# A change to a kernel

A Trainium2 kernel in Tile for eight cores. Each change is traced through the code before it is run; then its result is given, and at the end why.

## The inputs

From the reference program:

~~~python
kernel_name = 'mk_conv_preact_d2_conv_nchw256_0dce19'
~~~

The reference program's inputs, by name, type and shape, before any split over the cores:

~~~text
x: bfloat16 [16, 256, 64, 64]
L0_conv_W_qkv: bfloat16 [384, 256]
L0_conv_W_out: bfloat16 [256, 128]
L0_conv_b_out: bfloat16 [256]
L0_conv_g_norm: bfloat16 [256]
L0_conv_g_out: bfloat16 [256]
L1_conv_w_qkv: bfloat16 [768, 256]
L1_conv_w_dw: bfloat16 [768, 1, 5, 5]
L1_conv_w_pw: bfloat16 [96, 8, 8]
L1_conv_w_proj: bfloat16 [256, 512]
L1_conv_bn_gamma: bfloat16 [256]
L1_conv_bn_beta: bfloat16 [256]
L1_conv_bn_mean: bfloat16 [256]
L1_conv_bn_var: bfloat16 [256]
~~~

## The kernel

This version passes the check below. Parts that the changes do not touch are left out, as marked.

~~~python
import contextlib
import ml_dtypes
import numpy as np
import concourse.bass as bass
import concourse.tile as tile
from concourse import mybir
from concourse.libnrt import ArmIdentity
from concourse.kernels.custom_comms.operand import get_peer_info
DT = mybir.dt
BF = DT.bfloat16
F32 = DT.float32
AF = mybir.ActivationFunctionType
ALU = mybir.AluOpType
AX = mybir.AxisListType
POOL = mybir.EngineType.Pool
CORES = ("core_a", "core_b", "hbm")
GROUPS = [list(range(8))]
NIMG = 2
OUT_CHUNKS = 4
OUT_PX = 4096 // OUT_CHUNKS
STAGE = 546
FIRST_STORES = 8
def input_shard_spec():
    return {
        "x": (CORES, None, None, None),
        "L1_conv_w_dw": (CORES, None, None, None),
        "L1_conv_w_pw": (CORES, None, None),
    }
def _tap_selection():
    s = np.zeros((100, 2, 88, 32), np.float32)
    for half in range(2):
        for q in range(88):
            if q < 24:
                r, yo, xo = q // 8, (q % 8) // 4, q % 4
            else:
                r, yo, xo = (q - 24) // 16, (q - 24) % 16 // 4, q % 4
            for ys in range(2):
                for xs in range(4):
                    ky, kx = 2 * r + ys - yo, 4 * half + xs - xo
                    if 0 <= ky < 5 and 0 <= kx < 5:
                        for c in range(4):
                            s[c * 25 + ky * 5 + kx, half, q, c * 8 + ys * 4 + xs] = 1.0
    return s
def _block_mask(n):
    i = np.arange(128) // n
    return (i[:, None] == i[None, :]).astype(np.float32)
class Kernel:
    def __init__(self, tc, ins, outs):
        self.tc, self.nc, self.ins, self.out = tc, tc.nc, ins, outs[0]
        self.flip = 0
    def act(self, out, in_, func=AF.Copy, **kw):
        return self.nc.scalar.activation(out, in_, func, **kw)
    def evict_biased(self, out, in_, bias):
        self.flip ^= 1
        if self.flip:
            self.act(out, in_, AF.Identity, bias=bias)
        else:
            self.nc.vector.tensor_scalar(out, in_, bias, None, ALU.add)
    def transpose(self, out, in_):
        k = in_.shape[0]
        self.nc.tensor.transpose(out, in_, self.ident[0:k, 0:k])
    def column(self, pool, name, n):
        nc = self.nc
        t = pool.tile([128, n], BF, name=f"{name}_b")
        nc.scalar.dma_start(out=t[:], in_=self.ins[name][:].rearrange("(b p) -> p b", p=128))
        f = self.const.tile([128, n], F32, name=f"{name}_f")
        nc.vector.tensor_copy(f[:], t[:])
        return f
    def table(self, name, array, dtype=BF, pool=None, queue=None):
        nc = self.nc
        array = array.astype(ml_dtypes.bfloat16 if dtype == BF else np.float32)
        t = (pool or self.const).tile(list(array.shape), dtype, name=name)
        (queue or nc.scalar).dma_start(out=t[:], in_=nc.inline_tensor(array, name=name + "_src")[:, :])
        return t
    def constants(self):
        nc, const = self.nc, self.const
        self.ident = self.table("ident", np.eye(128))
        self.mean8 = self.table("mean8", _block_mask(8) / 8.0, F32)
        self.ones = const.tile([128, 128], BF, name="ones")
        nc.vector.memset(self.ones[:], 1.0)
        self.eps = const.tile([128, 3], F32, name="eps")
        for i, e in enumerate((1e-5, 1e-12, 1e-15)):
            nc.vector.memset(self.eps[:, i : i + 1], e)
    def late_constants(self):
        self.mask32 = self.table("mask32", _block_mask(32) * 32.0**-0.5, F32)
        self.mask8 = self.table("mask8", _block_mask(8), F32)
        xs = np.arange(128) % 4
        self.edge = self.table("edge", np.where(np.arange(128) < 64, xs >= 2, xs < 2)[:, None], F32)
    def rsqrt(self, out, in_, eps_col, tmp):
        self.act(tmp, in_, AF.Ln, bias=self.eps[:, eps_col : eps_col + 1])
        self.act(out, tmp, AF.Exp, scale=-0.5)
    def conv_weights(self, setup):
        nc, tc, ins = self.nc, self.tc, self.ins
        dw = setup.tile([12, 200], BF, name="dw")
        nc.scalar.dma_start(out=dw[:], in_=ins["L1_conv_w_dw"][:, :, :, :].rearrange("(g c) u a b -> g (c u a b)", g=12))
        pw = setup.tile([96, 8], BF, name="pw")
        nc.scalar.dma_start(out=pw[:], in_=ins["L1_conv_w_pw"][:, :, :].rearrange("g o c -> (g o) c"))
        rep = self.table("rep", np.tile(np.repeat(np.eye(8), 8, 1), (1, 2)), pool=setup)
        sel = self.table("sel", _tap_selection().reshape(100, 5632), pool=setup)
        sel = sel[:].rearrange("k (a b c) -> k a b c", a=2, b=88)
        dwT = setup.tile([100, 2, 12], BF, name="dwT")
        for hf in range(2):
            pt = self.ps_a.tile([128, 1024], BF, name="psa")
            self.transpose(pt[0:100, 0:12], dw[:, 100 * hf : 100 * hf + 100])
            nc.vector.tensor_copy(dwT[:, hf, :], pt[0:100, 0:12])
        pwT = setup.tile([8, 96], BF, name="pwT")
        pt = self.ps_a.tile([128, 1024], BF, name="psa")
        self.transpose(pt[0:8, 0:96], pw[:])
        nc.vector.tensor_copy(pwT[:], pt[0:8, 0:96])
        pr = self.ps_b.tile([128, 512], F32, name="psb")
        nc.tensor.matmul(pr[:, 0:96], rep[:], pwT[:], start=True, stop=True)
        pwr = setup.tile([128, 12, 8], BF, name="pwr")
        nc.vector.tensor_copy(pwr[:], pr[:, 0:96].rearrange("p (g o) -> p g o", g=12))
        ps = self.ps_a.tile([128, 512], F32, name="psa")
        taps = dwT[:].rearrange("k f (h t) -> k f t h", t=3)
        for q in range(88):
            for half in range(2):
                for hf in range(2):
                    rows = ps[64 * half + 32 * hf : 64 * half + 32 * hf + 32]
                    if q < 24:
                        o, i = rows[:, 8 * q : 8 * q + 8], taps[:, hf, 1:3, :]
                    else:
                        o, i = rows[:, 96 + 4 * q : 100 + 4 * q], taps[:, hf, 0, :]
                    nc.tensor.matmul(o, sel[:, half, q, :], i, start=True, stop=True, tile_position=(0, 64 * half + 32 * hf))
        bkv = setup.tile([128, 2, 4, 24], BF, name="bkv")
        nc.vector.tensor_copy(bkv[:], ps[:, 0:192].rearrange("p (q t h) -> p t h q", t=2, h=4))
        bq = setup.tile([128, 4, 64], BF, name="bq")
        nc.vector.tensor_copy(bq[:], ps[:, 192:448].rearrange("p (q h) -> p h q", h=4))
        wl = setup.tile([128, 3584], BF, name="wl")
        pwv = pwr[:].rearrange("p (h t) o -> p t h o", t=3)
        for t in range(3):
            for h in range(4):
                if t:
                    at = 768 * (t - 1) + 192 * h
                    o = wl[:, at : at + 192].rearrange("p (q o) -> p q o", o=8)
                    i0 = bkv[:, t - 1, h, :].unsqueeze(2).to_broadcast([128, 24, 8])
                    i1 = pwv[:, t, h, :].unsqueeze(1).to_broadcast([128, 24, 8])
                else:
                    o = wl[:, 1536 + 512 * h : 2048 + 512 * h].rearrange("p (r o x) -> p r o x", r=4, o=8)
                    i0 = bq[:, h, :].rearrange("p (r x) -> p r x", r=4).unsqueeze(2).to_broadcast([128, 4, 8, 16])
                    i1 = pwv[:, t, h, :].unsqueeze(1).unsqueeze(3).to_broadcast([128, 4, 8, 16])
                nc.vector.tensor_tensor(o, i0, i1, ALU.mult)
        self.wd = self.dram.tile([128, 8, 3584], BF, name="wd")
        gather = contextlib.ExitStack()
        cc = gather.enter_context(tc.collective(replica_groups=GROUPS, shared_outs=[self.wd[:]], sems=1))
        inc = cc.remote_dma_broadcast_einops(
            self.wd[:], wl[:], remote_sem=cc.sems[0], repeat="R p f -> S p R f"
        )
        def finish():
            cc.wait_inc(cc.sems[0], inc, acquire=[self.wd[:]])
            gather.close()
        return finish
    def weights0(self, setup):
        nc, ins, const, V = self.nc, self.ins, self.const, self.nc.vector
        self.w0 = const.tile([128, 2, 384], BF, name="w0")
        nat = setup.tile([128, 3, 256], BF, name="nat0")
        nc.sync.dma_start(out=nat[:], in_=ins["L0_conv_W_qkv"][:, :].rearrange("(b p) c -> p b c", p=128))
        g_norm = self.column(setup, "L0_conv_g_norm", 2)
        gn16 = const.tile([128, 2], F32, name="gn16")
        V.tensor_scalar(gn16[:], g_norm[:], 16.0, None, ALU.mult)
        for cb in range(2):
            pt = self.ps_a.tile([128, 1024], BF, name="psa")
            for b in range(3):
                self.transpose(pt[:, 128 * b : 128 * b + 128], nat[:, b, 128 * cb : 128 * cb + 128])
            V.tensor_scalar(self.w0[:, cb, :], pt[:, 0:384], gn16[:, cb : cb + 1], None, ALU.mult)
        g_out = self.column(setup, "L0_conv_g_out", 2)
        b_out = self.column(setup, "L0_conv_b_out", 2)
        self.g16 = const.tile([128, 2], F32, name="g16")
        V.tensor_scalar(self.g16[:], g_out[:], 16.0, None, ALU.mult)
        self.b_out = b_out
        self.bg = const.tile([128, 2], F32, name="bg")
        V.tensor_tensor(self.bg[:], b_out[:], self.g16[:], ALU.mult)
        self.wo = const.tile([128, 256], BF, name="wo")
        nat = setup.tile([128, 2, 128], BF, name="nat1")
        nc.sync.dma_start(out=nat[:], in_=ins["L0_conv_W_out"][:, :].rearrange("(b p) c -> p b c", p=128))
        pt = self.ps_a.tile([128, 1024], BF, name="psa")
        for b in range(2):
            self.transpose(pt[:, 128 * b : 128 * b + 128], nat[:, b, :])
        V.tensor_copy(self.wo[:], pt[:, 0:256])
    def weights1(self, setup):
        nc, ins, const, V = self.nc, self.ins, self.const, self.nc.vector
        gamma = self.column(setup, "L1_conv_bn_gamma", 2)
        beta = self.column(setup, "L1_conv_bn_beta", 2)
        mean = self.column(setup, "L1_conv_bn_mean", 2)
        var = self.column(setup, "L1_conv_bn_var", 2)
        tmp = const.tile([128, 2], F32, name="bntmp")
        inv = const.tile([128, 2], F32, name="bninv")
        self.rsqrt(inv[:], var[:], 0, tmp[:])
        V.tensor_tensor(inv[:], inv[:], gamma[:], ALU.mult)
        self.bnb = const.tile([128, 2], F32, name="bnb")
        V.tensor_tensor(tmp[:], mean[:], inv[:], ALU.mult)
        V.tensor_tensor(self.bnb[:], beta[:], tmp[:], ALU.subtract)
        self.w1 = const.tile([128, 2, 3, 2, 128], BF, name="w1")
        nat = setup.tile([128, 6, 256], BF, name="nat2")
        nc.sync.dma_start(out=nat[:], in_=ins["L1_conv_w_qkv"][:, :].rearrange("(b p) c -> p b c", p=128))
        for cb in range(2):
            pt = self.ps_a.tile([128, 1024], BF, name="psa")
# ... lines 198 to 202 left out
        self.wp = const.tile([128, 4, 256], BF, name="wp")
        nat = setup.tile([128, 2, 512], BF, name="nat3")
# ... lines 205 to 207 left out
        pt = self.ps_a.tile([128, 1024], BF, name="psa")
        for blk in range(4):
# ... lines 210 to 213 left out
    def group_norm(self, src, ring, spare=None):
        nc, V = self.nc, self.nc.vector
        st = self.small.tile([128, 2, 8, 6], F32, name="bnst" + ring)
        mv = self.small.tile([128, 2, 2], F32, name="bnmv" + ring)
        sq = self.small.tile([128, 2], F32, name="gnsq" + ring)
        n = 2 if spare is None else 1
        for cb in range(n):
            for c in range(8):
                V.bn_stats(st[:, cb, c, :], src[:, cb, 512 * c : 512 * c + 512])
            V.bn_aggr(mv[:, cb, :], st[:, cb, :, :])
        V.tensor_tensor(sq[:, 0:n], mv[:, 0:n, 0], mv[:, 0:n, 0], ALU.mult)
        V.tensor_tensor(mv[:, 0:n, 1], mv[:, 0:n, 1], sq[:, 0:n], ALU.add)
        if spare is not None:
            sums = self.small.tile([128, 2, 2], F32, name="gnsums")
            for half in range(2):
                xh = src[:, 1, 2048 * half : 2048 * half + 2048]
                self.act(spare[:, 0:2048], xh, AF.Copy, accum_out=sums[:, half, 0:1])
                self.act(spare[:, 2048:4096], xh, AF.Square, accum_out=sums[:, half, 1:2])
            V.tensor_tensor(mv[:, 1, :], sums[:, 0, :], sums[:, 1, :], ALU.add)
            V.tensor_scalar(mv[:, 1, :], mv[:, 1, :], 1.0 / 4096, None, ALU.mult)
        ps = (self.ps_b if ring == "psb" else self.ps_a).tile([128, 512], F32, name=ring)
        nc.tensor.matmul(ps[:, 0:4], self.mean8[:], mv[:].rearrange("p a b -> p (a b)"), start=True, stop=True)
        g = self.small.tile([128, 2, 2], F32, name="gng" + ring)
        V.tensor_copy(g[:].rearrange("p a b -> p (a b)"), ps[:, 0:4])
        V.tensor_tensor(sq[:], g[:, :, 0], g[:, :, 0], ALU.mult)
        V.tensor_tensor(sq[:], g[:, :, 1], sq[:], ALU.subtract)
        V.tensor_scalar(sq[:], sq[:], 0.0, None, ALU.max)
        rstd = self.small.tile([128, 2], F32, name="gnrstd" + ring)
        nb = self.small.tile([128, 2], F32, name="gnnb" + ring)
        tmp = self.small.tile([128, 2], F32, name="gntmp" + ring)
        self.rsqrt(rstd[:], sq[:], 0, tmp[:])
        V.tensor_tensor(nb[:], g[:, :, 0], rstd[:], ALU.mult)
        V.tensor_scalar(nb[:], nb[:], -1.0, None, ALU.mult)
        return rstd, nb
    def load(self, img, X):
        nc = self.nc
        xin = self.ins["x"][img].rearrange("(cb p) h w -> p cb (h w)", p=128)
        for cb in range(2):
            for k in range(2):
                nc.sync.dma_start(out=X[:, cb, 2048 * k : 2048 * k + 2048], in_=xin[:, cb, 2048 * k : 2048 * k + 2048])
    def sum_squares(self, ps, t0, sq):
        for k in range(4):
            for cb in range(2):
                self.nc.tensor.matmul(
                    ps[:, t0 + k : t0 + k + 1],
                    sq[:, cb, 128 * k : 128 * k + 128],
                    self.ones[:, 0:1],
                    start=cb == 0,
                    stop=cb == 1,
                )
    def layer0(self, img, X):
        nc, V, T = self.nc, self.nc.vector, self.nc.tensor
        xin = self.ins["x"][img].rearrange("(cb p) h w -> p cb (h w)", p=128)
        qT = self.l0.tile([128, 4096], BF, name="qT")
# ... lines 268 to 272 left out
        ssq = self.ps_q.tile([128, 512], F32, name="psq")
        lnq = self.small.tile([128, 32], F32, name="lnq")
        iv = self.small.tile([128, 32], F32, name="ivq", bufs=2)
        for c in range(8):
            xc = X[:, :, 512 * c : 512 * c + 512]
            sq = self.l0.tile([128, 2, 512], BF, name="sq", bufs=2)
# ... lines 279 to 284 left out
        KV = self.l0.tile([128, 32, 258], BF, name="KV")
        V.memset(KV[:, :, 256:258], 1.0)
        for t4 in range(8):
            psq = self.ps_q.tile([128, 512], F32, name="psq")
            for pr in range(2):
                ps = self.ps_b.tile([128, 512], F32, name="psb")
# ... lines 291 to 299 left out
            mx = self.small.tile([128, 16], F32, name="qmx", bufs=2)
            V.tensor_reduce(mx[:], qv, AX.X, ALU.max)
            qs = self.l0.tile([128, 512], F32, name="qs")[:].rearrange("p (a b) -> p a b", b=32)
            V.tensor_tensor(qs, qv, mx[:].unsqueeze(2).to_broadcast([128, 16, 32]), ALU.subtract)
            eq = self.l0.tile([128, 512], BF, name="eq", bufs=2)[:].rearrange("p (a b) -> p a b", b=32)
# ... lines 305 to 312 left out
            sm = self.small.tile([128, 16], F32, name="qsum", bufs=2)
            V.tensor_reduce(sm[:], eq, AX.X, ALU.add)
            rs = self.small.tile([128, 16], F32, name="qrec", bufs=2)
            V.reciprocal(rs[:], sm[:])
            nc.gpsimd.tensor_tensor(eq, eq, rs[:].unsqueeze(2).to_broadcast([128, 16, 32]), ALU.mult)
            pt = self.ps_b.tile([128, 1024], BF, name="psb")
# ... lines 319 to 321 left out
        K = KV[:, :, 0:128]
        mt = self.l0.tile([128, 8, 128], BF, name="sq", bufs=2)
# ... lines 324 to 330 left out
        pt = self.ps_b.tile([128, 1024], BF, name="psb")
        self.transpose(pt[:, 0:128], mt[:, 0, :])
        km = self.small.tile([128, 1], F32, name="km")
        V.tensor_reduce(km[:], pt[:, 0:128], AX.X, ALU.max)
        dg = self.small.tile([128, 128], BF, name="kdiag")
        V.tensor_scalar(dg[:], self.ident[:], km[:, 0:1], None, ALU.mult)
        ps = self.ps_b.tile([128, 512], F32, name="psb")
        T.matmul(ps[:, 0:128], self.ones[:], dg[:], start=True, stop=True)
        mb = self.small.tile([128, 128], BF, name="kmb")
# ... lines 340 to 342 left out
        ctx = self.ps_q.tile([128, 512], F32, name="psq")
        for t in range(32):
            T.matmul(ctx[:, 0:129], KV[:, t, 0:128], KV[:, t, 128:257], start=t == 0, stop=t == 31)
        rd = self.small.tile([128, 1], F32, name="krec")
        V.reciprocal(rd[:], ctx[:, 128:129])
        cn = self.small.tile([128, 128], BF, name="ctxn")
        V.scalar_tensor_tensor(cn[:], ctx[:, 0:128], rd[:, 0:1], self.mask32[:], ALU.mult, ALU.mult)
        pt = self.ps_b.tile([128, 1024], BF, name="psb")
        self.transpose(pt[:, 0:128], cn[:])
        ct = self.small.tile([128, 128], BF, name="ctxT")
        V.tensor_copy(ct[:], pt[:, 0:128])
        ps = self.ps_b.tile([128, 512], F32, name="psb")
        T.matmul(ps[:, 0:256], ct[:], self.wo[:], start=True, stop=True)
        Mt = self.small.tile([128, 256], BF, name="Mt")
        V.tensor_copy(Mt[:], ps[:, 0:256])
        for c in range(8):
            sl = slice(512 * c, 512 * c + 512)
            xr = self.l0.tile([128, 2, 512], BF, name="xr", bufs=2)
            nc.sync.dma_start(out=xr[:], in_=xin[:, :, sl])
            og = self.l0.tile([128, 2, 512], BF, name="og", bufs=2)
            s2 = self.l0.tile([128, 2, 512], BF, name="sq", bufs=2)
            for ob in range(2):
                ps = self.ps_b.tile([128, 512], F32, name="psb")
                T.matmul(ps[:], Mt[:, 128 * ob : 128 * ob + 128], qT[:, sl], start=True, stop=True)
                self.act(s2[:, ob, :], ps[:], AF.Square, bias=self.b_out[:, ob : ob + 1])
                V.tensor_scalar(og[:, ob, :], ps[:], self.g16[:, ob : ob + 1], self.bg[:, ob : ob + 1], ALU.mult, ALU.add)
            ssq = self.ps_q.tile([128, 512], F32, name="psq")
            self.sum_squares(ssq, 0, s2)
            ln = self.small.tile([128, 4], F32, name="lno", bufs=2)
            iv = self.small.tile([128, 4], BF, name="ivo", bufs=2)
            self.rsqrt(iv[:], ssq[:, 0:4], 1, ln[:])
            ps = self.ps_b.tile([128, 512], F32, name="psb")
            for k in range(4):
                T.matmul(
                    ps[:, 128 * k : 128 * k + 128],
                    iv[:, k : k + 1].to_broadcast([128, 128]),
                    self.ident[:],
                    start=True,
                    stop=True,
                )
            ivb = self.l0.tile([128, 512], BF, name="eq", bufs=2)
            self.act(ivb[:], ps[:])
            for ob in range(2):
                V.tensor_tensor(og[:, ob, :], og[:, ob, :], ivb[:], ALU.mult)
                (V, nc.gpsimd)[ob].tensor_tensor(X[:, ob, sl], og[:, ob, :], xr[:, ob, :], ALU.add)
    def kv_weights(self, blk, Tk, Tv):
        nc, V, T = self.nc, self.nc.vector, self.nc.tensor
        acc = self.ps_c.tile([128, 512], F32, name="acc")
        for i in range(32):
            T.matmul(acc[:, 0:129], Tk[:, i, :], Tv[:, i, 0:129], start=i == 0, stop=i == 31)
        kv = self.small.tile([128, 128], BF, name="kvB")
        V.tensor_tensor(kv[:], acc[:, 0:128], self.mask8[:], ALU.mult)
        ks = self.small.tile([128, 1], F32, name="ksum")
        V.tensor_copy(ks[:], acc[:, 128:129])
        D = self.small.tile([128, 128], BF, name=f"D{blk}")
        V.tensor_scalar(D[:], self.mask8[:], ks[:, 0:1], None, ALU.mult)
        pt = self.ps_a.tile([128, 1024], BF, name="psa")
        self.transpose(pt[:, 0:128], kv[:])
        kt = self.small.tile([128, 128], BF, name="kvT")
        V.tensor_copy(kt[:], pt[:, 0:128])
        ps = self.ps_a.tile([128, 512], F32, name="psa")
        T.matmul(ps[:, 0:256], kt[:], self.wp[:, blk, :], start=True, stop=True)
        Fw = self.small.tile([128, 256], BF, name=f"F{blk}")
        V.tensor_copy(Fw[:], ps[:, 0:256])
        self.D[blk], self.F[blk] = D, Fw
    def normalise_q(self, blk):
        nc, V, T = self.nc, self.nc.vector, self.nc.tensor
        q = self.Q[blk]
        for c in range(8):
            sl = slice(512 * c, 512 * c + 512)
            ps = self.ps_a.tile([128, 512], F32, name="psa")
            T.matmul(ps[:], self.D[blk][:], q[:, sl], start=True, stop=True)
            self.act(ps[:], ps[:], AF.Ln, bias=self.eps[:, 2:3])
            r = self.l1.tile([128, 512], BF, name="r1", bufs=2)
            self.act(r[:], ps[:], AF.Exp, scale=-1.0)
            V.tensor_tensor(q[:, sl], q[:, sl], r[:], ALU.mult)
    def project(self, X, t, u):
        nc, T = self.nc, self.nc.tensor
        st = self.st[self.st_turn]
        self.st_turn ^= 1
        xv = X[:].rearrange("p cb (i y j x) -> p cb y x i j", i=32, y=2, j=16, x=4)
        for y in range(2):
            for x in range(4):
                ps = self.ps_a.tile([128, 512], F32, name="psa")
                for cb in range(2):
                    T.matmul(ps[:], self.w1n[:, cb, t, u, :], xv[:, cb, y, x], start=cb == 0, stop=cb == 1)
                ph, base = self.phase(y, x)
                self.evict_biased(st[:, ph, base : base + 512], ps[:], self.qkvb[:, 2 * t + u : 2 * t + u + 1])
        return st
    def phase(self, y, x):
        return 4 * y + (x + 2) % 4, 17 if x >= 2 else 16
    def pixel_major(self, st, dst, relu):
        for y in range(2):
            for xp in range(2):
                pt = self.ps_a.tile([128, 1024], BF, name="psa")
                for k in range(8):
                    ph, base = self.phase(y, 2 * xp + k // 4)
                    lo = base + 128 * (k % 4)
                    self.transpose(pt[:, 128 * k : 128 * k + 128], st[:, ph, lo : lo + 128])
                n = 8 * (2 * y + xp)
                src = pt[:].rearrange("p (a b) -> p a b", a=8)
                if relu:
                    self.nc.vector.tensor_scalar(dst[:, n : n + 8, 0:128], src, 0.0, None, ALU.max)
                else:
                    self.nc.vector.tensor_copy(dst[:, n : n + 8, 0:128], src)
    def windows(self, st, part):
        nc = self.nc
        G = self.l1.tile([128, 8, 544], BF, name="G", bufs=3)
        for k in range(8):
            src = st[64 * part + 8 * k : 64 * part + 8 * k + 8]
            self.last_dma = nc.sync.dma_start(out=G[0:64, k, :], in_=src[:, :, 0:544])
            nc.gpsimd.dma_start(out=G[64:128, k, :], in_=src[:, :, 1:545])
        for half in range(2):
            p = slice(64 * half, 64 * half + 64)
            edge = G[p].rearrange("p k (i j) -> p k i j", j=16)[:, :, :, 15 * half]
            nc.gpsimd.tensor_scalar(edge, edge, self.edge[p, 0:1], None, ALU.mult)
        return G
    def conv(self, st, t, u, dst):
        nc, T = self.nc, self.nc.tensor
        for part in range(2):
            G = self.windows(st, part)
            self.drip()
            if t == 0:
                self.conv_q(G, u, part, dst)
                continue
            W = self.l1.tile([128, 2048], BF, name="W", bufs=2)
            r0 = 4 * u + 2 * part
            nc.sync.dma_start(
                out=W[:, 0:1536].rearrange("p (r f) -> p r f", r=2), in_=self.wd[:, r0 : r0 + 2, 768 * (t - 1) : 768 * t]
            )
            for m in range(4):
                ps = self.ps_a.tile([128, 512], F32, name="psa")
                for k in range(8):
                    for r in range(3):
                        lo = 16 * (8 * m + r)
                        T.matmul(
                            ps[:, 64 * k : 64 * k + 64],
                            G[:, k, lo : lo + 128],
                            W[:, 192 * k + 64 * r : 192 * k + 64 * r + 64],
                            start=r == 0,
                            stop=r == 2,
                        )
                o = dst[:, 8 * m : 8 * m + 8, 64 * part : 64 * part + 64].rearrange("p x (g o) -> p g x o", o=8)
                self.act(o, ps[:].rearrange("p (g x o) -> p g x o", g=8, o=8), AF.Relu if t == 1 else AF.Copy)
    def conv_q(self, G, u, part, dst):
        nc, T = self.nc, self.nc.tensor
        for quad in range(2):
            W = self.l1.tile([128, 2048], BF, name="W", bufs=2)
            nc.sync.dma_start(out=W[:], in_=self.wd[:, 4 * u + 2 * part + quad, 1536:3584])
            self.drip()
            qs = self.l1.tile([128, 4, 256], BF, name="qagg", bufs=2)
            for pr in range(2):
                ps = self.ps_a.tile([128, 512], F32, name="psa")
                for k in range(2):
                    kk = 2 * pr + k
                    rows = G[:, 4 * quad + kk, :].rearrange("p (i j) -> p i j", j=16)
                    for r in range(4):
                        T.matmul(
                            ps[:, 256 * k : 256 * k + 256],
                            W[:, 512 * kk + 128 * r : 512 * kk + 128 * r + 128],
                            rows[:, r : r + 31 : 2, :],
                            start=r == 0,
                            stop=r == 3,
                        )
                self.act(qs[:, 2 * pr : 2 * pr + 2, :].rearrange("p a b -> p (a b)"), ps[:], AF.Relu)
            g = 8 * part + 4 * quad
            for k in range(4):
                o = dst[8 * (g + k) : 8 * (g + k) + 8, :].rearrange("o (x f) -> o x f", x=16)
                nc.gpsimd.dma_start(out=o, in_=qs[:, k, :])
    def layer1(self, img, X, meanwhile):
        nc, V, T = self.nc, self.nc.vector, self.nc.tensor
        rstd, nb = self.group_norm(X, "psa")
        nbb = self.small.tile([128, 2], BF, name="nbb")
        V.tensor_copy(nbb[:], nb[:])
        self.w1n = self.l1.tile([128, 2, 3, 2, 128], BF, name="w1n", bufs=2)
        for cb in range(2):
            V.tensor_scalar(self.w1n[:, cb], self.w1[:, cb], rstd[:, cb : cb + 1], None, ALU.mult)
        ps = self.ps_a.tile([128, 512], F32, name="psa")
        for b in range(6):
            for cb in range(2):
                T.matmul(ps[:, b : b + 1], self.w1[:, cb, b // 2, b % 2, :], nbb[:, cb : cb + 1], start=cb == 0, stop=cb == 1)
        self.qkvb = self.small.tile([128, 6], F32, name="qkvb", bufs=2)
        V.tensor_copy(self.qkvb[:], ps[:, 0:6])
        self.Q = [self.l1.tile([128, 4096], BF, name=f"Q{b}") for b in range(4)]
        self.D, self.F = {}, {}
        Tk, Tv = self.pm
        for u in range(2):
            stk = self.project(X, 1, u)
            self.pixel_major(stk, Tk, True)
            stv = self.project(X, 2, u)
            self.pixel_major(stv, Tv, False)
            self.kv_weights(u, Tk, Tv)
            stq = self.project(X, 0, u)
            self.conv(stk, 1, u, Tk)
            if img and u == 0:
                meanwhile()
                self.pending = list(self.first_stores(self.first_y))
            for y in range(2):
                for x in range(4):
                    ph, base = self.phase(y, x)
                    o = self.Q[u][:, 512 * (4 * y + x) : 512 * (4 * y + x) + 512]
                    V.tensor_scalar(o, stq[:, ph, base : base + 512], 0.0, None, ALU.max)
            self.conv(stv, 2, u, Tv)
            self.conv(stq, 0, u, self.Q[2 + u])
            self.normalise_q(u)
            self.kv_weights(2 + u, Tk, Tv)
            self.normalise_q(2 + u)
            if u == 0 and not img:
                meanwhile()
    def project_out(self, img, X):
        nc, V, T = self.nc, self.nc.vector, self.nc.tensor
        if img:
            y = self.l0.tile([128, 32, 258], BF, name="KV")[:].rearrange("p a b -> p (a b)")[:, 0:8192]
            y = y.rearrange("p (c o x) -> p o c x", c=OUT_CHUNKS, o=2)
        else:
            y = X[:].rearrange("p o (c x) -> p o c x", c=OUT_CHUNKS)
        for one in self.pending:
            self.store(*one, behind=self.last_dma)
        self.pending = []
        for c in range(OUT_CHUNKS):
            for s in range(OUT_PX // 512):
                for ob in range(2):
                    ps = self.ps_a.tile([128, 512], F32, name="psa")
                    for pr in range(4):
                        i = (c * OUT_PX + s * 512) // 128 + pr
                        for blk in range(4):
                            Q = self.Q[blk][:]
                            if blk < 2:
                                rhs = Q.rearrange("p (y x i j) -> p i y j x", y=2, x=4, i=32)[:, i]
                            else:
                                rhs = Q.rearrange("p (h y x i j) -> p i h y j x", h=2, y=2, x=4, i=16)[:, i // 2, i % 2]
                            T.matmul(
                                ps[:, 128 * pr : 128 * pr + 128],
                                self.F[blk][:, 128 * ob : 128 * ob + 128],
                                rhs,
                                start=blk == 0,
                                stop=blk == 3,
                            )
                    px = c * OUT_PX + s * 512
                    V.scalar_tensor_tensor(
                        y[:, ob, c, s * 512 : s * 512 + 512], ps[:], self.bnb[:, ob : ob + 1], X[:, ob, px : px + 512], ALU.add, ALU.add
                    )
            if img:
                self.deliver(1 + c, y[:, :, c], True)
                px = slice(c * OUT_PX, (c + 1) * OUT_PX)
                for ob in range(2):
                    self.store(self.out_view(1, ob)[0][:, px], y[:, ob, c])
                    self.store(self.out_view(1, ob)[1:8][:, :, px], self.rd[1 + c][1:8, :, ob, :])
        if not img:
            self.first_y = X[:]
            self.deliver(0, X[:], False)
    def deliver(self, n, y, wait):
        tc, cc = self.tc, self.cc
        rd, sem = self.rd[n], cc.sems[n]
        for arm in tc.SwitchCoreId([POOL], n=128):
            rank = arm.logical % 8
            base = arm.logical - rank
            if rank:
                to = get_peer_info(arm.pa, self.pa[base])
                cc.remote_dma(
                    rd[rank],
                    y,
                    remote_sem=sem,
                    pid=to.peer_pid,
                    routing_id=to.peer_routing_id,
                    dma_engine_mask=to.peer_dma_mask,
                )
            else:
                if n == 0:
                    to = get_peer_info(arm.pa, arm.pa)
# ... lines 613 to 620 left out
                    )
                    cc.wait_inc(own, bin(to.peer_dma_mask).count("1"), acquire=[self.own[:]])
                if wait:
                    self.arrive(arm, n)
    def arrive(self, arm, n):
        base = arm.logical - arm.logical % 8
        total = sum(bin(get_peer_info(self.pa[base + r], arm.pa).peer_dma_mask).count("1") for r in range(1, 8))
        self.cc.wait_inc(self.cc.sems[n], total, acquire=[self.rd[n][:]])
    def await_first(self):
        for arm in self.tc.SwitchCoreId([POOL], n=128):
            if arm.logical % 8 == 0:
                self.arrive(arm, 0)
    def out_view(self, img, ob):
        return self.out[:, :, :, :].rearrange("(r m) (o p) h w -> m o r p (h w)", m=NIMG, o=2)[img, ob]
    def store(self, out, in_, behind=None):
        one = self.nc.sync.dma_start(out=out, in_=in_, cond=self.is0)
        if behind is not None:
            order = mybir.DependencyInfo(mybir.DependencyClass.NoSync, mybir.DependencyReason.DATA)
            self.tc.add_manual_dep(one.ins, behind.ins.name, order, reason="store after the relayout")
    def first_stores(self, y):
        n = 4096 // FIRST_STORES
        for c in range(FIRST_STORES):
            px = slice(n * c, n * c + n)
            for ob in range(2):
                yield self.out_view(0, ob)[1:8][:, :, px], self.rd[0][1:8, :, ob, px]
        for ob in range(2):
            yield self.out_view(0, ob)[0], y[:, ob]
    def drip(self):
        if self.pending:
            self.store(*self.pending.pop(0), behind=self.last_dma)
    def run(self):
# ... lines 652 to 655 left out
        with (
            nc.allow_low_precision(reason="bf16 activations"),
            tc.tile_pool(name="dram", bufs=1, space=bass.MemoryType.DRAM) as self.dram,
# ... lines 659 to 666 left out
        ):
            self.rd = [self.dram.tile([8, 128, 2, 4096], BF, name="rd0")]
            self.rd += [self.dram.tile([8, 128, 2, OUT_PX], BF, name=f"rd{n + 1}") for n in range(OUT_CHUNKS)]
            self.own = self.dram.tile([128, 16], BF, name="own")
            xs = [xbuf.tile([128, 2, 4096], BF, name=f"X{i}") for i in range(NIMG)]
# ... lines 672 to 682 left out
            with (
                tc.sbuf_pool(name="l1", bufs=1, reuse_waits="tile") as self.l1,
                tc.collective(
                    replica_groups=GROUPS,
# ... lines 687 to 689 left out
            ):
                self.st = [self.l1.tile([128, 8, STAGE], BF, name=f"st{i}") for i in range(2)]
                self.st_turn = 0
                self.pm = (self.l1.tile([128, 32, 128], BF, name="Tk"), self.l1.tile([128, 32, 130], BF, name="Tv"))
# ... lines 694 to 698 left out
                self.project_out(0, xs[0])
                self.layer1(1, xs[1], self.await_first)
                self.project_out(1, xs[1])
def kernel(tc, ins, outs):
    Kernel(tc, ins, outs).run()
~~~

## The check

Each version is built for the chip and then run in the instruction-level simulator with its race detector on. The run must end, and the outputs must be finite and agree with the reference within bounds. A version can fail by a data race, a semaphore race, a deadlock, NaN or inf, wrong values, a read of memory that it has not written, or a refusal by the build. The simulator fills memory that was never written with NaN and refuses most reads of bytes that still belong to an earlier tile. Tile gives a tile its slot at its first write; tiles of one tag take their slots in the order in which the code first writes them, while other ready work may be reordered; a deadlock over slots is found when the kernel is built. The race detector takes semaphore waits and drains, with what follows from them, as order. Queue order serves between TensorE's matmuls and transposes, except in the row-tile case below; on another engine it does not order a compute instruction's write after an earlier compute instruction's read, whatever the distance. It also counts as data races, when nothing orders them, two engines on one PSUM bank and 32-partition quadrant, reads included; two matmuls from different row tiles of one tiling mode into one bank and quadrant; and two Pool instructions in which different Q7 cores both read or both write the same 16 partitions, the cores being counted from each operand's start partition. A wait on an engine's compute instruction covers its earlier compute instructions. Most reads of SBUF or PSUM bytes last written under another tensor's name are refused, padding included.

## Change 1, to the kernel above

~~~diff
--- before.py
+++ after.py
@@ -27,13 +27,10 @@
         "L1_conv_w_pw": (CORES, None, None),
     }
 def _tap_selection():
-    s = np.zeros((100, 2, 88, 32), np.float32)
+    s = np.zeros((100, 2, 24, 32), np.float32)
     for half in range(2):
-        for q in range(88):
-            if q < 24:
-                r, yo, xo = q // 8, (q % 8) // 4, q % 4
-            else:
-                r, yo, xo = (q - 24) // 16, (q - 24) % 16 // 4, q % 4
+        for q in range(24):
+            r, yo, xo = q // 8, (q % 8) // 4, q % 4
             for ys in range(2):
                 for xs in range(4):
                     ky, kx = 2 * r + ys - yo, 4 * half + xs - xo
@@ -85,7 +82,11 @@
         self.mask32 = self.table("mask32", _block_mask(32) * 32.0**-0.5, F32)
         self.mask8 = self.table("mask8", _block_mask(8), F32)
         xs = np.arange(128) % 4
-        self.edge = self.table("edge", np.where(np.arange(128) < 64, xs >= 2, xs < 2)[:, None], F32)
+        self.edge = self.table("edge", np.stack([xs >= 2, xs < 2], 1), F32)
+        head = np.arange(128) // 8
+        pick = head[:, None] == np.arange(32)[None, :]
+        self.pick = self.table("pick", pick, F32)
+        self.spread = self.table("spread", np.tile(pick.T, (4, 1)))
     def rsqrt(self, out, in_, eps_col, tmp):
         self.act(tmp, in_, AF.Ln, bias=self.eps[:, eps_col : eps_col + 1])
         self.act(out, tmp, AF.Exp, scale=-0.5)
@@ -96,8 +97,8 @@
         pw = setup.tile([96, 8], BF, name="pw")
         nc.scalar.dma_start(out=pw[:], in_=ins["L1_conv_w_pw"][:, :, :].rearrange("g o c -> (g o) c"))
         rep = self.table("rep", np.tile(np.repeat(np.eye(8), 8, 1), (1, 2)), pool=setup)
-        sel = self.table("sel", _tap_selection().reshape(100, 5632), pool=setup)
-        sel = sel[:].rearrange("k (a b c) -> k a b c", a=2, b=88)
+        sel = self.table("sel", _tap_selection().reshape(100, 1536), pool=setup)
+        sel = sel[:].rearrange("k (a b c) -> k a b c", a=2, b=24)
         dwT = setup.tile([100, 2, 12], BF, name="dwT")
         for hf in range(2):
             pt = self.ps_a.tile([128, 1024], BF, name="psa")
@@ -113,38 +114,46 @@
         nc.vector.tensor_copy(pwr[:], pr[:, 0:96].rearrange("p (g o) -> p g o", g=12))
         ps = self.ps_a.tile([128, 512], F32, name="psa")
         taps = dwT[:].rearrange("k f (h t) -> k f t h", t=3)
-        for q in range(88):
+        for q in range(24):
             for half in range(2):
                 for hf in range(2):
-                    rows = ps[64 * half + 32 * hf : 64 * half + 32 * hf + 32]
-                    if q < 24:
-                        o, i = rows[:, 8 * q : 8 * q + 8], taps[:, hf, 1:3, :]
-                    else:
-                        o, i = rows[:, 96 + 4 * q : 100 + 4 * q], taps[:, hf, 0, :]
-                    nc.tensor.matmul(o, sel[:, half, q, :], i, start=True, stop=True, tile_position=(0, 64 * half + 32 * hf))
-        bkv = setup.tile([128, 2, 4, 24], BF, name="bkv")
-        nc.vector.tensor_copy(bkv[:], ps[:, 0:192].rearrange("p (q t h) -> p t h q", t=2, h=4))
-        bq = setup.tile([128, 4, 64], BF, name="bq")
-        nc.vector.tensor_copy(bq[:], ps[:, 192:448].rearrange("p (q h) -> p h q", h=4))
-        wl = setup.tile([128, 3584], BF, name="wl")
+                    row = 64 * half + 32 * hf
+                    nc.tensor.matmul(
+                        ps[row : row + 32, 12 * q : 12 * q + 12],
+                        sel[:, half, q, :],
+                        taps[:, hf],
+                        start=True,
+                        stop=True,
+                        tile_position=(0, row),
+                    )
+        band = setup.tile([128, 3, 4, 24], BF, name="band")
+        for t in range(3):
+            nc.vector.tensor_copy(band[:, t], ps[:, 0:288].rearrange("p (q t h) -> p t h q", t=3, h=4)[:, t])
+        wl = setup.tile([128, 3, 4, 192], BF, name="wl")
         pwv = pwr[:].rearrange("p (h t) o -> p t h o", t=3)
         for t in range(3):
             for h in range(4):
                 if t:
-                    at = 768 * (t - 1) + 192 * h
-                    o = wl[:, at : at + 192].rearrange("p (q o) -> p q o", o=8)
-                    i0 = bkv[:, t - 1, h, :].unsqueeze(2).to_broadcast([128, 24, 8])
-                    i1 = pwv[:, t, h, :].unsqueeze(1).to_broadcast([128, 24, 8])
+                    o = wl[:, t, h].rearrange("p (q o) -> p q o", o=8)
+                    i0 = band[:, t, h].unsqueeze(2).to_broadcast([128, 24, 8])
+                    i1 = pwv[:, t, h].unsqueeze(1).to_broadcast([128, 24, 8])
                 else:
-                    o = wl[:, 1536 + 512 * h : 2048 + 512 * h].rearrange("p (r o x) -> p r o x", r=4, o=8)
-                    i0 = bq[:, h, :].rearrange("p (r x) -> p r x", r=4).unsqueeze(2).to_broadcast([128, 4, 8, 16])
-                    i1 = pwv[:, t, h, :].unsqueeze(1).unsqueeze(3).to_broadcast([128, 4, 8, 16])
+                    o = wl[:, t, h].rearrange("p (r o x) -> p r o x", r=3, o=8)
+                    i0 = band[:, t, h].rearrange("p (r x) -> p r x", r=3).unsqueeze(2).to_broadcast([128, 3, 8, 8])
+                    i1 = pwv[:, t, h].unsqueeze(1).unsqueeze(3).to_broadcast([128, 3, 8, 8])
                 nc.vector.tensor_tensor(o, i0, i1, ALU.mult)
-        self.wd = self.dram.tile([128, 8, 3584], BF, name="wd")
+        wp = setup.tile([128, 6, 2, 192], BF, name="wpair")
+        for half in range(2):
+            for e in range(2):
+                nc.sync.dma_start(
+                    out=wp[64 * e : 64 * e + 64, :, half, :],
+                    in_=wl[64 * half : 64 * half + 64].rearrange("p t (g e) f -> p (t g) e f", e=2)[:, :, e],
+                )
+        self.wd = self.dram.tile([128, 8, 2304], BF, name="wd")
         gather = contextlib.ExitStack()
         cc = gather.enter_context(tc.collective(replica_groups=GROUPS, shared_outs=[self.wd[:]], sems=1))
         inc = cc.remote_dma_broadcast_einops(
-            self.wd[:], wl[:], remote_sem=cc.sems[0], repeat="R p f -> S p R f"
+            self.wd[:], wp[:].rearrange("p a b f -> p (a b f)"), remote_sem=cc.sems[0], repeat="R p f -> S p R f"
         )
         def finish():
             cc.wait_inc(cc.sems[0], inc, acquire=[self.wd[:]])
@@ -394,8 +403,8 @@
         V.tensor_tensor(kv[:], acc[:, 0:128], self.mask8[:], ALU.mult)
         ks = self.small.tile([128, 1], F32, name="ksum")
         V.tensor_copy(ks[:], acc[:, 128:129])
-        D = self.small.tile([128, 128], BF, name=f"D{blk}")
-        V.tensor_scalar(D[:], self.mask8[:], ks[:, 0:1], None, ALU.mult)
+        D = self.small.tile([128, 32], BF, name=f"D{blk}")
+        V.tensor_scalar(D[:], self.pick[:], ks[:, 0:1], None, ALU.mult)
         pt = self.ps_a.tile([128, 1024], BF, name="psa")
         self.transpose(pt[:, 0:128], kv[:])
         kt = self.small.tile([128, 128], BF, name="kvT")
@@ -408,14 +417,23 @@
     def normalise_q(self, blk):
         nc, V, T = self.nc, self.nc.vector, self.nc.tensor
         q = self.Q[blk]
-        for c in range(8):
-            sl = slice(512 * c, 512 * c + 512)
+        for half in range(2):
             ps = self.ps_a.tile([128, 512], F32, name="psa")
-            T.matmul(ps[:], self.D[blk][:], q[:, sl], start=True, stop=True)
+            for j in range(4):
+                px = 2048 * half + 512 * j
+                T.matmul(
+                    ps[32 * j : 32 * j + 32, :], self.D[blk][:], q[:, px : px + 512], start=True, stop=True, tile_position=(0, 32 * j)
+                )
             self.act(ps[:], ps[:], AF.Ln, bias=self.eps[:, 2:3])
             r = self.l1.tile([128, 512], BF, name="r1", bufs=2)
             self.act(r[:], ps[:], AF.Exp, scale=-1.0)
-            V.tensor_tensor(q[:, sl], q[:, sl], r[:], ALU.mult)
+            for j in range(4):
+                px = 2048 * half + 512 * j
+                pr = self.ps_a.tile([128, 512], F32, name="psa")
+                T.matmul(
+                    pr[:], self.spread[32 * j : 32 * j + 32, :], r[32 * j : 32 * j + 32, :], start=True, stop=True, tile_position=(32 * j, 0)
+                )
+                V.tensor_tensor(q[:, px : px + 512], q[:, px : px + 512], pr[:], ALU.mult)
     def project(self, X, t, u):
         nc, T = self.nc, self.nc.tensor
         st = self.st[self.st_turn]
@@ -447,68 +465,69 @@
                     self.nc.vector.tensor_copy(dst[:, n : n + 8, 0:128], src)
     def windows(self, st, part):
         nc = self.nc
-        G = self.l1.tile([128, 8, 544], BF, name="G", bufs=3)
-        for k in range(8):
-            src = st[64 * part + 8 * k : 64 * part + 8 * k + 8]
-            self.last_dma = nc.sync.dma_start(out=G[0:64, k, :], in_=src[:, :, 0:544])
-            nc.gpsimd.dma_start(out=G[64:128, k, :], in_=src[:, :, 1:545])
+        G = self.l1.tile([128, 2, 4, 544], BF, name="G", bufs=3)
+        for k in range(4):
+            src = st[64 * part + 16 * k : 64 * part + 16 * k + 16]
+            self.last_dma = nc.sync.dma_start(out=G[:, 0, k, :], in_=src[:, :, 0:544])
+        nc.gpsimd.tensor_copy(G[:, 1, :, 0:543], G[:, 0, :, 1:544])
         for half in range(2):
-            p = slice(64 * half, 64 * half + 64)
-            edge = G[p].rearrange("p k (i j) -> p k i j", j=16)[:, :, :, 15 * half]
-            nc.gpsimd.tensor_scalar(edge, edge, self.edge[p, 0:1], None, ALU.mult)
+            edge = G[:, half].rearrange("p k (i j) -> p k i j", j=16)[:, :, 0:34, 15 * half]
+            nc.gpsimd.tensor_scalar(edge, edge, self.edge[:, half : half + 1], None, ALU.mult)
         return G
     def conv(self, st, t, u, dst):
         nc, T = self.nc, self.nc.tensor
+        steps = [(half, r) for half in range(2) for r in range(3)]
         for part in range(2):
+            W = self.l1.tile([128, 1536], BF, name="W", bufs=2)
+            r0 = 4 * u + 2 * part
+            nc.sync.dma_start(
+                out=W[:].rearrange("p (r f) -> p r f", r=2), in_=self.wd[:, r0 : r0 + 2, 768 * t : 768 * t + 768]
+            )
             G = self.windows(st, part)
             self.drip()
-            if t == 0:
-                self.conv_q(G, u, part, dst)
-                continue
-            W = self.l1.tile([128, 2048], BF, name="W", bufs=2)
-            r0 = 4 * u + 2 * part
-            nc.sync.dma_start(
-                out=W[:, 0:1536].rearrange("p (r f) -> p r f", r=2), in_=self.wd[:, r0 : r0 + 2, 768 * (t - 1) : 768 * t]
-            )
-            for m in range(4):
-                ps = self.ps_a.tile([128, 512], F32, name="psa")
-                for k in range(8):
-                    for r in range(3):
-                        lo = 16 * (8 * m + r)
-                        T.matmul(
-                            ps[:, 64 * k : 64 * k + 64],
-                            G[:, k, lo : lo + 128],
-                            W[:, 192 * k + 64 * r : 192 * k + 64 * r + 64],
-                            start=r == 0,
-                            stop=r == 2,
-                        )
-                o = dst[:, 8 * m : 8 * m + 8, 64 * part : 64 * part + 64].rearrange("p x (g o) -> p g x o", o=8)
-                self.act(o, ps[:].rearrange("p (g x o) -> p g x o", g=8, o=8), AF.Relu if t == 1 else AF.Copy)
-    def conv_q(self, G, u, part, dst):
-        nc, T = self.nc, self.nc.tensor
-        for quad in range(2):
-            W = self.l1.tile([128, 2048], BF, name="W", bufs=2)
-            nc.sync.dma_start(out=W[:], in_=self.wd[:, 4 * u + 2 * part + quad, 1536:3584])
-            self.drip()
-            qs = self.l1.tile([128, 4, 256], BF, name="qagg", bufs=2)
-            for pr in range(2):
-                ps = self.ps_a.tile([128, 512], F32, name="psa")
-                for k in range(2):
-                    kk = 2 * pr + k
-                    rows = G[:, 4 * quad + kk, :].rearrange("p (i j) -> p i j", j=16)
-                    for r in range(4):
-                        T.matmul(
-                            ps[:, 256 * k : 256 * k + 256],
-                            W[:, 512 * kk + 128 * r : 512 * kk + 128 * r + 128],
-                            rows[:, r : r + 31 : 2, :],
-                            start=r == 0,
-                            stop=r == 3,
-                        )
-                self.act(qs[:, 2 * pr : 2 * pr + 2, :].rearrange("p a b -> p (a b)"), ps[:], AF.Relu)
-            g = 8 * part + 4 * quad
-            for k in range(4):
-                o = dst[8 * (g + k) : 8 * (g + k) + 8, :].rearrange("o (x f) -> o x f", x=16)
-                nc.gpsimd.dma_start(out=o, in_=qs[:, k, :])
+            W = W[:].rearrange("p (g b r f) -> p g b r f", g=4, b=2, r=3)
+            for pair in range(2):
+                ps = [self.ps_a.tile([128, 512], F32, name="psa") for _ in range(2)]
+                if t == 0:
+                    for n, (half, r) in enumerate(steps):
+                        for pl in range(2):
+                            for e in range(2):
+                                rows = slice(64 * e, 64 * e + 64)
+                                T.matmul(
+                                    ps[e][64 * pl : 64 * pl + 64, :],
+                                    W[rows, 2 * pair + pl, half, r, :],
+                                    G[rows, half, 2 * pair + pl, 16 * r : 16 * r + 512],
+                                    start=n == 0,
+                                    stop=n == 5,
+                                    tile_position=(64 * e, 64 * pl),
+                                )
+                    qs = self.l1.tile([128, 2, 512], BF, name="qagg", bufs=2)
+                    for e in range(2):
+                        self.act(qs[:, e, :], ps[e][:], AF.Relu)
+                        for pl in range(2):
+                            h = 8 * part + 2 * (2 * pair + pl) + e
+                            nc.gpsimd.dma_start(
+                                out=dst[8 * h : 8 * h + 8, :].rearrange("o (x f) -> o x f", x=8), in_=qs[64 * pl : 64 * pl + 64, e, :]
+                            )
+                    continue
+                for m in range(2):
+                    for k in range(4):
+                        for n, (half, r) in enumerate(steps):
+                            lo = 16 * (8 * (2 * pair + m) + r)
+                            for e in range(2):
+                                rows = slice(64 * e, 64 * e + 64)
+                                T.matmul(
+                                    ps[e][:].rearrange("p (m x g o) -> p m x g o", m=2, x=8, g=4)[:, m, :, k, :],
+                                    G[rows, half, k, lo : lo + 128],
+                                    W[rows, k, half, r, :],
+                                    start=n == 0,
+                                    stop=n == 5,
+                                    tile_position=(64 * e, 0),
+                                )
+                for e in range(2):
+                    o = dst[:, 16 * pair : 16 * pair + 16, 64 * part : 64 * part + 64]
+                    o = o.rearrange("p x (g e o) -> p x g e o", g=4, e=2)[:, :, :, e, :]
+                    self.act(o, ps[e][:].rearrange("p (x g o) -> p x g o", x=16, g=4), AF.Relu if t == 1 else AF.Copy)
     def layer1(self, img, X, meanwhile):
         nc, V, T = self.nc, self.nc.vector, self.nc.tensor
         rstd, nb = self.group_norm(X, "psa")
@@ -567,10 +586,7 @@
                         i = (c * OUT_PX + s * 512) // 128 + pr
                         for blk in range(4):
                             Q = self.Q[blk][:]
-                            if blk < 2:
-                                rhs = Q.rearrange("p (y x i j) -> p i y j x", y=2, x=4, i=32)[:, i]
-                            else:
-                                rhs = Q.rearrange("p (h y x i j) -> p i h y j x", h=2, y=2, x=4, i=16)[:, i // 2, i % 2]
+                            rhs = Q.rearrange("p (y x i j) -> p i y j x", y=2, x=4, i=32)[:, i]
                             T.matmul(
                                 ps[:, 128 * pr : 128 * pr + 128],
                                 self.F[blk][:, 128 * ob : 128 * ob + 128],
~~~

### Trace

1. Hunks in order.
- `_tap_selection`: 88 tap columns become 24.
- `late_constants`: `edge` becomes [128,2]; new `pick` [128,32] F32 and `spread` [128,128] BF.
- `sel` reshaped to [100,2,24,32].
- `conv_weights`: matmuls write 12 columns per q of one `psa` tile; new `band`; `wl` [128,3,4,192]; new `wpair` filled by four DMAs; `wd` row 2304.
- Broadcast source is `wpair`.
- `kv_weights`: `D` [128,32] from `pick`.
- `normalise_q`: four column-tiled matmuls, Ln, Exp, four row-tiled matmuls into `pr` tiles.
- `windows`: `G` [128,2,4,544]; four sync DMAs; the gpsimd DMAs become one Pool `tensor_copy`; `edge` views changed.
- `conv`: `W` [128,1536]; two `psa` tiles per pair, row tiles 0 and 64; `conv_q` removed; `qagg` [128,2,512].
- `project_out`: one `rhs` layout for all blocks.

2. `conv_weights` PSUM. q=0 writes columns 0:12, q=12 144:156, q=23 276:288, on rows 0, 32, 64, 96. All matmuls use row tile 0 and `start=True, stop=True`; clearing bits leaves earlier data in place. `taps[:, hf]` is [100,3,4], 12 elements in (t,h) order, matching `"p (q t h) -> p t h q"` over 0:288. All 288 columns are written on 128 partitions before `band` reads them.

3. `wl`, `wpair`, `wd`. The twelve `tensor_tensor` calls cover 3×4×192. For t=0, q = 8r + (4yo+xo), so `(r x)` with x=8 fits. Each DMA writes `wp[64e:64e+64, :, half, :]` [64,6,192] from a [64,6,192] source; the four (half,e) pairs fill the tile. A row is 6×2×192 = 2304, ordered t, g, half, f, so 768 per t. `conv` reads `768*t : 768*t+768` for ranks r0, r0+1; t=2 ends at 2304, r0 at most 6. `W` then reads (rank, g) as g=4, b=half, r=3, f=64. Head = 8·part + 4·rank + 2g + e, equal to `h = 8*part + 2*(2*pair+pl) + e`. The weight layout is consistent.

4. `windows` DMAs. k=0, part 0: `st[0:16, :, 0:544]` is 16×8 rows of 544 onto 128 partitions of `G[:, 0, 0, :]`; partition = 8·channel + phase, so e=0 is partitions 0:64 and e=1 is 64:128. k=3, part 1 reads `st[112:128]`. All of `G[:, 0]` is written.

5. The shifted copy. `nc.gpsimd.tensor_copy(G[:, 1, :, 0:543], G[:, 0, :, 1:544])` works on SBUF, bf16, both operands from partition 0, legal for Pool. It writes columns 0..542 of each `G[:, 1, k]`. The removed DMA wrote 0:544 from `src[:, :, 1:545]`, so column 543 was written before. Does anything still write column 543 of half 1? The sync DMAs target `G[:, 0, k, :]` only, and no memset is printed in `windows`. Elements `G[:, 1, k, 543]`, k=0..3, have no writer.

6. Who reads column 543? The edge view is `"p k (i j) -> p k i j", j=16`, so i runs over 544/16 = 34 rows, and `0:34` keeps all of them. half=0: j=0, columns 0, 16, …, 528 of `G[:, 0]`, all written. half=1: j=15, columns 15, 31, …, 271 (i=16), …, 16·33+15 = 543 (i=33). `nc.gpsimd.tensor_scalar(edge, edge, self.edge[:, 1:2], None, ALU.mult)` therefore reads `G[:, 1, k, 543]` on all 128 partitions. On the first call (image 0, u=0, `conv(stk, 1, 0, Tk)`, part 0) these bytes are either never written or belong to an earlier tile, since `l1` follows the setup and layer-0 pools. This is a read of memory the tile has not written, on every schedule.

7. Does the value spread? The matmuls read, for t=0, `16r : 16r+512`, at most column 543 exclusive of 544: r=2 gives 32:544, which includes 543. For t>0, pair=1, m=1, r=2: `lo = 16*(24+2) = 416`, range 416:544, again including 543. A NaN times 0 or 1 stays NaN, so if the bytes are NaN-filled and the read is let through, NaN enters `Tk` pixels, then `kv_weights` sums over all pixels. The unwritten read comes first either way.

8. Pool neighbours. The half=0 `tensor_scalar` writes `G[:, 0]` j=0 columns after the copy read them (16, 32, …), a write after read on one engine; the half=1 one reads what the copy wrote. Both dependencies lie on tile `G`, visible in access patterns, and Tile tracks RAW and WAR per tile and emits the waits. All operands start at partition 0, so core k keeps partitions 16k..16k+15. The order also matters for values: copy column c comes from c+1, with multiples of 16 landing at j=15; phases with xs<2 keep the unmasked value, as the copy precedes the mask.

9. `conv` PSUM, t=0. `ps[0]` takes row tile 0, `ps[1]` row tile 64: separate tiles, separate banks. pl=0 writes partitions 0:64, pl=1 64:128, different quadrants, so each `start=n == 0` clears only its own group. N=512 fits a bank. For t>0 the groups (m,k) run one after another per bank, six steps each; a later start clears bits of finished groups only. The strided output covers 8×8 = 64 columns, runs of 8; eight groups fill 512. Two `psa` slots live at once needs bufs≥2; the pool line in `run` is left out.

10. `normalise_q`. `D[p, m] = pick·ks`, zero for m≥16. Rows 16..31 of each quadrant become 0, Ln(1e-15) ≈ −34.5, Exp gives 1e15, finite in bf16; `spread` rows 16..31 are zero, so they add 0. Rows m<16 give the head sum, spread back to 8 partitions each. Each `pr` is its own tile; a reused slot waits on the VectorE read, which waited on the earlier row tile's matmul. `ps` is dead after Exp, so slots free up.

11. `qagg` and `project_out`. PSUM rows are (o, x=8), columns (i=32, j=16); the DMA gives `dst` (yo xo)(i j), matching `"p (y x i j)"` with i=32. h covers 0..15, so `Q[2+u]` is fully written. `pick` and `spread` come from `late_constants`, whose call site is left out. Space: `G` unchanged at 8704 B, `W` shrinks, `qagg` unchanged.

12. Weighing. Shapes, banks and layouts close in steps 2–4 and 8–11; a builder refusal remains possible only through unseen lines. The fault of steps 5–6 is certain and is met at the first `windows` call: the half=1 edge instruction reads `G[:, 1, k, 543]`, which nothing writes. With SBUF reused from earlier pools the read should be refused as stale data; NaN downstream is the second candidate. The forecast is a failure by a read of unwritten memory.

Verdict before the run: it reads memory that it has not written, or goes out of bounds (chance of passing: 3 in 100).

### Result

The version read memory that it had not written, or went out of bounds.

~~~text
concourse.bass_interp.WorkerFailure: Worker process crashed during simulation: 1 (exit code 1), 2 (exit code 1), 3 (exit code 1), 4 (exit code 1), 5 (exit code 1), 6 (exit code 1), 7 (exit code 1), 8 (exit code 1)
Worker 1 raised RuntimeError: Attempt to read data for sbuf tensor G_1546 (id: 195) accessed memory that's partially uninitialized
(The other workers' errors are in this exception's `raised`, and on stderr.)
~~~

## Trying a fix

Steps 5 and 6 found it: the partially uninitialized `G_1546` is `G`, whose `G[:, 1, k, 543]` has no writer. Step 7 shows matmuls reading it too, so narrowing the edge view cannot suffice. The repair must supply padding zeros there.

~~~diff
--- before.py
+++ after.py
@@ -470,4 +470,5 @@
             src = st[64 * part + 16 * k : 64 * part + 16 * k + 16]
             self.last_dma = nc.sync.dma_start(out=G[:, 0, k, :], in_=src[:, :, 0:544])
+        nc.gpsimd.memset(G[:, 1, :, 543:544], 0.0)
         nc.gpsimd.tensor_copy(G[:, 1, :, 0:543], G[:, 0, :, 1:544])
         for half in range(2):
~~~

The memset and the copy together write all 544 columns of half 1 before the edge product and the matmuls. Zero is the right value: `st` holds pixels only up to column 528, and column 544 is likely zero padding. The memset starts at partition 0 like its Pool neighbours and takes no space. The remaining risk is a fault in the row-tiled convolutions or `normalise_q`, which the crash hid; their layouts appear to close. Chance of passing: 85 in 100.

The patched version passed the check.

The run confirms that the zeroed column lets the whole kernel pass; the patched version was not run on a chip. It cures the fault and gives up no part of the change, at one small Pool `memset` per `windows` call. That `st` is zero at column 544 was a guess at left-out lines. A DMA of `src[:, :, 544:545]` into that column should also supply it, since the old kernel took its last column from there; that was not run.

## Why change 1 failed

The check's rule decides the case: most reads of memory that the version has not written are refused, the edge product's among them, and one unwritten element in the access pattern is enough. In the old kernel the gpsimd DMA from `src[:, :, 1:545]` filled the whole shifted half, its last column included, from `st`.

On a chip (not run) the column holds stale SBUF bytes. The mask `xs < 2` zeroes them only for xs ≥ 2, and only finite ones. By `_tap_selection`, row i=33 is met at r=2, where ys=1 gives ky ≥ 4: ky=4 for yo=1, with kx = 4+xs−xo valid for xs=0 and xs=1. Those weights are nonzero, so stale bytes enter the convolution's last row and the `kv_weights` sums. A chip is harmed too.

The trace in hindsight. Steps 5 and 6 decided it, and their arithmetic holds: the copy ends at 542 and the edge view reads 543. Step 12 expected a refusal as stale data; the message speaks of uninitialized memory instead. The read is refused before any NaN spreads, and the build accepted the kernel. Step 6's claim about what `l1` follows, step 9's `psa` slot count and step 11's `late_constants` call site rested on left-out lines of `run`. For the layer-0 pool the claim of step 6 is doubtful even so: `project_out(1, xs[1])`, printed inside the `l1` block, still takes its `KV` tile from `self.l0`. The patched version differs only in `windows`, so the check accepts the other changed places as they stand.

To carry over. When a shifted DMA from a wider staging tile is replaced by an on-chip shifted copy inside the destination tile, the copy loses its last column unless the tile is widened or that column is filled separately. Compare the last column written with the largest column that the edge views and matmul windows read.
